# A change to a kernel

A Trainium2 kernel in Tile for eight cores. Each change is traced through the code before it is run; then its result is given, and at the end why.

## The inputs

From the reference program:

~~~python
kernel_name = 'mk_conv_seq_d2_conv_nchw512_f4ee38'
~~~

The reference program's inputs, by name, type and shape, before any split over the cores:

~~~text
x: bfloat16 [8, 512, 32, 32]
L0_conv_gn_weight: bfloat16 [512]
L0_conv_gn_bias: bfloat16 [512]
L0_conv_w_qkv: bfloat16 [1536, 512]
L0_conv_b_qkv: bfloat16 [1536]
L0_conv_w_proj: bfloat16 [512, 512]
L0_conv_b_proj: bfloat16 [512]
L1_conv_gamma: bfloat16 [512]
L1_conv_beta: bfloat16 [512]
L1_conv_q_w: bfloat16 [512, 512]
L1_conv_q_b: bfloat16 [512]
L1_conv_k_w: bfloat16 [512, 512]
L1_conv_k_b: bfloat16 [512]
L1_conv_v_w: bfloat16 [512, 512]
L1_conv_v_b: bfloat16 [512]
L1_conv_p_w: bfloat16 [512, 512]
L1_conv_p_b: bfloat16 [512]
~~~

## The kernel

This version passes the check below.

~~~python
from collections import deque
from contextlib import ExitStack
from concourse import bass, mybir
from concourse.libnrt import PhysicalAddress, logical_to_physical_core_id
from concourse.kernels.custom_comms.operand import get_peer_info
ET = mybir.EngineType
AF = mybir.ActivationFunctionType
OP = mybir.AluOpType
BF = mybir.dt.bfloat16
F32 = mybir.dt.float32
T = 1024
C = 512
def input_shard_spec():
    return {"x": (("core_a", "core_b", "hbm"), None, None, None)}
def make_identity(nc, t):
    nc.gpsimd.memset(t, 1.0)
    nc.gpsimd.affine_select(out=t, in_=t, pattern=[[-1, 128]], compare_op=OP.is_equal, fill=0.0, base=0, channel_multiplier=1)
def make_blocks(nc, t, size, value):
    n = 128 // size
    v = t.rearrange("p (g i) -> p g i", i=size)
    nc.gpsimd.memset(t, value)
    nc.gpsimd.affine_select(out=v, in_=v, pattern=[[-size, n], [0, size]], compare_op=OP.is_ge, fill=0.0, base=0, channel_multiplier=1)
    nc.gpsimd.affine_select(out=v, in_=v, pattern=[[size, n], [0, size]], compare_op=OP.is_ge, fill=0.0, base=size - 1, channel_multiplier=-1)
def kernel(tc, ins, outs):
    nc = tc.nc
    out = outs[0]
    ov = out.rearrange("b (ct p) h w -> p b ct (h w)", p=128)
    x_d = ins["x"].rearrange("b (ct p) h w -> p (b ct) (h w)", p=128)
    CH = 256
    NCH = T // CH
    with ExitStack() as es:
        const = es.enter_context(tc.tile_pool(name="const", bufs=1))
        work = es.enter_context(tc.tile_pool(name="work", bufs=1))
        pp = es.enter_context(tc.tile_pool(name="pp", bufs=2))
        pc = es.enter_context(tc.tile_pool(name="pc", bufs=2))
        small = es.enter_context(tc.tile_pool(name="small", bufs=4))
        psS = es.enter_context(tc.tile_pool(name="psS", bufs=3, space=bass.MemoryType.PSUM))
        psM = es.enter_context(tc.tile_pool(name="psM", bufs=2, space=bass.MemoryType.PSUM))
        es.enter_context(tc.manual_schedule(engines={ET.PE}))
        x = work.tile([128, 4, T], BF, name="x")
        for ct in range(4):
            (nc.sync if ct % 2 == 0 else nc.scalar).dma_start(out=x[:, ct], in_=x_d[:, ct])
        rows = const.tile([48, 128], BF, name="rows")
        nc.gpsimd.memset(rows[:], 0.0)
        bq = ins["L0_conv_b_qkv"].rearrange("(hp h2 three j) -> three hp h2 j", h2=2, three=3, j=64)
        GW, GB, BP, GAM, BET, QB, VB2, PB, BQ, BV = range(10)
        names = {GW: "L0_conv_gn_weight", GB: "L0_conv_gn_bias", BP: "L0_conv_b_proj", GAM: "L1_conv_gamma", BET: "L1_conv_beta",
                 QB: "L1_conv_q_b", VB2: "L1_conv_v_b", PB: "L1_conv_p_b"}
        for i in (GW, GB, BQ, BV, BP, GAM, BET, QB, VB2, PB):
            if i in names:
                nc.gpsimd.dma_start(out=rows[4 * i:4 * i + 4, :], in_=ins[names[i]].rearrange("(a b) -> a b", b=128))
            else:
                nc.gpsimd.dma_start(out=rows[4 * i:4 * i + 4, :].rearrange("a (h2 j) -> a h2 j", h2=2), in_=bq[0 if i == BQ else 2])
        wr = [work.tile([128, 4, C], BF, name=f"wr{k}") for k in range(3)]
        wsrc = ins["L0_conv_w_qkv"].rearrange("(hp h2 three j) c -> three h2 j hp c", h2=2, three=3, j=64)
        for k in range(3):
            for h2 in range(2):
                nc.sync.dma_start(out=wr[k][64 * h2:64 * h2 + 64], in_=wsrc[k, h2])
        def load_w(name):
            t = work.tile([128, 4, C], BF, name="r_" + name)
            nc.sync.dma_start(out=t[:], in_=ins[name].rearrange("(ot p) c -> p ot c", p=128))
            return t
        w_pr, w_p2r, w_vr, w_qr, w_kr = [load_w(n) for n in ("L0_conv_w_proj", "L1_conv_p_w", "L1_conv_v_w", "L1_conv_q_w", "L1_conv_k_w")]
        warm = const.tile([128, 1], F32, name="warm")
        nc.vector.memset(warm[:], 0.0)
        nc.scalar.activation(warm[:], warm[:], AF.Exp)
        ident = const.tile([128, 128], BF, name="ident")
        make_identity(nc, ident[:])
        m16 = const.tile([128, 128], F32, name="m16")
        make_blocks(nc, m16[:], 16, 1.0 / 16)
        m64 = const.tile([128, 128], F32, name="m64")
        make_blocks(nc, m64[:], 64, 1.0 / 64)
        ones = const.tile([128, 128], BF, name="ones")
        nc.gpsimd.memset(ones[:], 1.0)
        mhalf = const.tile([128, 4], F32, name="mhalf")
        nc.gpsimd.memset(mhalf[:], -0.5)
        orow = const.tile([1, 128], F32, name="orow")
        nc.gpsimd.memset(orow[:], 1.0)
        erow = const.tile([1, 4, 2], F32, name="erow")
        nc.gpsimd.memset(erow[:, :, 0:1], 0.0)
        nc.gpsimd.memset(erow[:, :, 1:2], 1e-5)
        vt = [work.tile([128, 8, 65], BF, name=f"vt{i}") for i in range(8)]
        for sb in range(8):
            nc.gpsimd.memset(vt[sb][:, :, 64:65], 1.0)
        def transpose_half(src, dst, half):
            ps = psM.tile([128, 2, C], BF, tag="m", name="tps")
            for i in range(2):
                ct = half * 2 + i
                for ot in range(4):
                    nc.tensor.transpose(ps[:, i, ot * 128:(ot + 1) * 128], src[:, ot, ct * 128:(ct + 1) * 128], ident[:])
            nc.vector.tensor_copy(dst[:, 2 * half:2 * half + 2], ps[:])
        def affine(st, mat, w, b, lo, hi, name):
            n = hi - lo
            g = psM.tile([128, 4, 2], F32, tag="m", name="gps")
            gf = g[:, 0:n].rearrange("p a b -> p (a b)")
            nc.tensor.matmul(gf, lhsT=orow[:], rhs=erow[:, 0:n].rearrange("p a b -> p (a b)"), start=True, stop=False)
            nc.tensor.matmul(gf, lhsT=mat[:], rhs=st[:, lo:hi].rearrange("p a b -> p (a b)"), start=False, stop=True)
            gs = small.tile([128, 4, 2], F32, name="gs")
            nc.vector.tensor_copy(gs[:, 0:n], g[:, 0:n])
            var = small.tile([128, 4], F32, name="var")
            nc.vector.tensor_tensor(var[:, 0:n], gs[:, 0:n, 0], gs[:, 0:n, 0], OP.mult)
            nc.vector.tensor_tensor(var[:, 0:n], gs[:, 0:n, 1], var[:, 0:n], OP.subtract)
            nc.vector.tensor_scalar(var[:, 0:n], in0=var[:, 0:n], scalar1=1e-5, scalar2=None, op0=OP.max)
            rs = small.tile([128, 4], F32, name="rs")
            nc.gpsimd.tensor_tensor(rs[:, 0:n], var[:, 0:n], mhalf[:, 0:n], OP.pow)
            a = small.tile([128, 4], F32, name="a_" + name)
            d = small.tile([128, 4], F32, name="d_" + name)
            nc.vector.tensor_tensor(a[:, 0:n], rs[:, 0:n], w[:, lo:hi], OP.mult)
            nc.vector.tensor_tensor(d[:, 0:n], gs[:, 0:n, 0], a[:, 0:n], OP.mult)
            nc.vector.tensor_tensor(d[:, 0:n], d[:, 0:n], b[:, lo:hi], OP.subtract)
            return a, d
        st1 = const.tile([128, 4, 2], F32, name="st1")
        junk = work.tile([128, T], BF, name="junk")
        for ct in (0, 2, 3):
            bs = small.tile([128, 2, 6], F32, name="bs")
            for k in range(2):
                nc.vector.bn_stats(bs[:, k], x[:, ct, k * 512:(k + 1) * 512])
            ag = small.tile([128, 2], F32, name="ag")
            nc.vector.bn_aggr(ag[:], bs[:].rearrange("p a b -> p (a b)"))
            nc.vector.tensor_copy(st1[:, ct, 0:1], ag[:, 0:1])
            nc.vector.scalar_tensor_tensor(st1[:, ct, 1:2], in0=ag[:, 0:1], scalar=ag[:, 0:1], in1=ag[:, 1:2], op0=OP.mult, op1=OP.add)
        nc.scalar.activation(junk[:], x[:, 1], AF.Identity, scale=1.0 / T, accum_out=st1[:, 1, 0:1])
        nc.scalar.activation(junk[:], x[:, 1], AF.Square, scale=1.0 / 32, accum_out=st1[:, 1, 1:2])
        vps = psM.tile([128, 48], BF, tag="m", name="vps")
        nc.tensor.transpose(vps[:], rows[:], ident[:48, :48])
        vec = const.tile([128, 12, 4], F32, name="vec")
        nc.vector.tensor_copy(vec[:].rearrange("p a b -> p (a b)"), vps[:])
        vecb = const.tile([128, 12, 4], BF, name="vecb")
        nc.vector.tensor_copy(vecb[:].rearrange("p a b -> p (a b)"), vps[:])
        wT = [work.tile([128, 4, C], BF, name=f"wT{k}") for k in range(3)]
        for k in range(2):
            for half in range(2):
                transpose_half(wr[k], wT[k], half)
        a1, d1 = affine(st1, m16, vec[:, GW], vec[:, GB], 0, 4, "g1")
        h = work.tile([128, 4, T], BF, name="h")
        for ct in range(4):
            nc.vector.tensor_scalar(h[:, ct], in0=x[:, ct], scalar1=a1[:, ct:ct + 1], scalar2=d1[:, ct:ct + 1], op0=OP.mult, op1=OP.subtract)
        q = [work.tile([128, T], BF, name=f"q{i}") for i in range(4)]
        k_ = [work.tile([128, T], BF, name=f"k{i}") for i in range(4)]
        aT = work.tile([128, 8, C], BF, name="aT")
        a_ = work.tile([128, 4, T], BF, name="a_")
        rl0 = const.tile([128, 16, 4], F32, name="rl0")
        def qk_half(hp, w, th):
            dst = (q if w == 0 else k_)[hp]
            ps = psM.tile([128, 512], F32, tag="m", name="qps")
            for ct in range(4):
                nc.tensor.matmul(ps[:], lhsT=wT[w][:, ct, hp * 128:(hp + 1) * 128], rhs=h[:, ct, th * 512:(th + 1) * 512], start=ct == 0, stop=ct == 3)
            if w == 1:
                nc.vector.tensor_copy(dst[:, th * 512:(th + 1) * 512], ps[:])
            else:
                nc.vector.tensor_scalar(dst[:, th * 512:(th + 1) * 512], in0=ps[:], scalar1=vec[:, BQ, hp:hp + 1], scalar2=None, op0=OP.add)
        def v_proj(sb):
            ps = psM.tile([128, 512], F32, tag="m", name="vps2")
            for ct in range(4):
                nc.tensor.matmul(ps[:], lhsT=h[:, ct, sb * 128:(sb + 1) * 128], rhs=wT[2][:, ct], start=ct == 0, stop=ct == 3)
            nc.vector.tensor_copy(vt[sb][:, :, 0:64], ps[:].rearrange("p (a b) -> p a b", b=64))
        def scores(hp, P, sb):
            for th in range(2):
                S = psS.tile([128, 2, 512], F32, tag="S", name="S")
                for e in range(2):
                    nc.tensor.matmul(S[:, e], lhsT=k_[hp][64 * e:64 * e + 64, sb * 128:(sb + 1) * 128],
                                     rhs=q[hp][64 * e:64 * e + 64, th * 512:(th + 1) * 512], start=True, stop=True)
                nc.scalar.activation(P[:, :, sb, th * 512:(th + 1) * 512], S[:], AF.Exp, scale=0.125)
        def attend(hp, P, e, half):
            head = 2 * hp + e
            ps = psM.tile([128, 4, 65], F32, tag="m", name="avps")
            for i in range(4):
                tb = half * 4 + i
                for sb in range(8):
                    nc.tensor.matmul(ps[:, i], lhsT=P[:, e, sb, tb * 128:(tb + 1) * 128], rhs=vt[sb][:, head], start=sb == 0, stop=sb == 7)
            r = rl0[:, 2 * head + half]
            nc.vector.reciprocal(r, ps[:, :, 64])
            nc.vector.tensor_tensor(aT[:, half * 4:half * 4 + 4, head * 64:head * 64 + 64], ps[:, :, 0:64],
                                    r.unsqueeze(2).broadcast_to([128, 4, 64]), OP.mult)
        def flip(hp):
            tp = psM.tile([128, T], BF, tag="m", name="atp")
            for tb in range(8):
                nc.tensor.transpose(tp[:, tb * 128:(tb + 1) * 128], aT[:, tb, hp * 128:(hp + 1) * 128], ident[:])
            nc.vector.tensor_copy(a_[:, hp], tp[:])
        wpT = work.tile([128, 4, C], BF, name="wpT")
        wp2T = work.tile([128, 4, C], BF, name="wp2T")
        M = work.tile([128, 4, C], BF, name="M", tag="wr0")
        NT = work.tile([128, 4, C], BF, name="NT", tag="wr1")
        def fold(dst, l, r, cb):
            ps = psM.tile([128, 512], F32, tag="m", name="fps")
            for ot in range(4):
                nc.tensor.matmul(ps[:], lhsT=l[:, ot, cb * 128:(cb + 1) * 128], rhs=r[:, ot], start=ot == 0, stop=ot == 3)
            nc.vector.tensor_copy(dst[:, cb], ps[:])
        b0 = const.tile([128, 4], F32, name="b0")
        b1 = const.tile([128, 4], F32, name="b1")
        ub = const.tile([128, 4], F32, name="ub")
        def carried(b, wl, col, add):
            ps = psM.tile([128, 4], F32, tag="m", name="bps")
            for ob in range(4):
                for ct in range(4):
                    nc.tensor.matmul(ps[:, ob:ob + 1], lhsT=wl[:, ct, ob * 128:(ob + 1) * 128], rhs=vecb[:, col, ct:ct + 1], start=ct == 0, stop=ct == 3)
            if add is None:
                nc.vector.tensor_copy(b[:], ps[:])
            else:
                nc.vector.tensor_tensor(b[:], ps[:], vec[:, add], OP.add)
        for w in range(2):
            for th in range(2):
                qk_half(0, w, th)
        for half in range(2):
            transpose_half(wr[2], wT[2], half)
        qk = lambda hp: [lambda w=w, th=th: qk_half(hp, w, th) for w in range(2) for th in range(2)]
        av = lambda hp: [lambda e=e, half=half: attend(hp, P[hp], e, half) for e in range(2) for half in range(2)] + [lambda: flip(hp)]
        P = [None] * 4
        fill = {
            0: qk(1) + [lambda sb=sb: v_proj(sb) for sb in range(8)],
            1: qk(2) + av(0) + [lambda half=half: transpose_half(w_pr, wpT, half) for half in range(2)],
            2: qk(3) + av(1) + [lambda half=half: transpose_half(w_p2r, wp2T, half) for half in range(2)],
            3: [lambda: carried(b0, wpT, BV, BP), lambda: carried(b1, wp2T, VB2, PB), lambda: carried(ub, w_kr, QB, None)]
               + av(2) + [lambda cb=cb: fold(M, w_qr, w_kr, cb) for cb in range(4)] + [lambda cb=cb: fold(NT, w_vr, wp2T, cb) for cb in range(4)],
        }
        for hp in range(4):
            P[hp] = pp.tile([128, 2, 8, T], BF, tag="P", name="P")
            todo, n = deque(fill[hp]), len(fill[hp])
            for sb in range(8):
                scores(hp, P[hp], sb)
                while todo and (n - len(todo)) * 8 < n * (sb + 1):
                    todo.popleft()()
        x1 = work.tile([128, 4, T], BF, name="x1")
        xb = work.tile([128, 4, T], BF, name="xb", tag="x")
        h2 = work.tile([128, 4, T], BF, name="h2", tag="h")
        u = work.tile([128, 4, T], BF, name="u", tag="aT")
        st2 = const.tile([128, 4, 2], F32, name="st2")
        pr = {}
        def proj(ob, cts):
            if ob not in pr:
                pr[ob] = psS.tile([128, T], F32, tag="S", name="pps")
            for th in range(2):
                for ct in cts:
                    nc.tensor.matmul(pr[ob][:, th * 512:(th + 1) * 512], lhsT=wpT[:, ct, ob * 128:(ob + 1) * 128],
                                     rhs=a_[:, ct, th * 512:(th + 1) * 512], start=ct == 0, stop=ct == 3)
        def finish0(ob):
            s1 = small.tile([128, 1], F32, name="s1")
            nc.vector.scalar_tensor_tensor(x1[:, ob], in0=pr[ob][:], scalar=b0[:, ob:ob + 1], in1=x[:, ob], op0=OP.add, op1=OP.add, accum_out=s1[:])
            nc.vector.tensor_scalar(st2[:, ob, 0:1], in0=s1[:], scalar1=1.0 / T, scalar2=None, op0=OP.mult)
            nc.scalar.activation(junk[:], x1[:, ob], AF.Square, scale=1.0 / 32, accum_out=st2[:, ob, 1:2])
        def norm2(ob):
            a, d = affine(st2, m64, vec[:, GAM], vec[:, BET], ob, ob + 1, "g2")
            nc.vector.tensor_scalar(h2[:, ob], in0=x1[:, ob], scalar1=a[:, 0:1], scalar2=d[:, 0:1], op0=OP.mult, op1=OP.subtract)
        attend(3, P[3], 0, 0)
        attend(3, P[3], 0, 1)
        attend(3, P[3], 1, 0)
        attend(3, P[3], 1, 1)
        proj(0, (0, 1, 2))
        flip(3)
        proj(1, (0, 1, 2))
        proj(0, (3,))
        finish0(0)
        proj(1, (3,))
        finish0(1)
        proj(2, (0, 1, 2, 3))
        finish0(2)
        norm2(0)
        proj(3, (0, 1, 2, 3))
        finish0(3)
        ut = {}
        def u_part(cb, th, cts):
            if (cb, th) not in ut:
                if cb < 3:
                    if (cb, 0) not in ut:
                        both = psS.tile([128, T], F32, tag="S", name="ups")
                        ut[cb, 0], ut[cb, 1] = both[:, 0:512], both[:, 512:1024]
                else:
                    ut[cb, th] = psM.tile([128, 512], F32, tag="m", name="ups2")[:]
            for ct in cts:
                nc.tensor.matmul(ut[cb, th], lhsT=M[:, ct, cb * 128:(cb + 1) * 128], rhs=h2[:, ct, th * 512:(th + 1) * 512], start=ct == 0, stop=ct == 3)
        norm2(1)
        u_part(0, 0, (0,)); u_part(0, 1, (0,)); u_part(1, 0, (0,)); u_part(1, 1, (0,))
        norm2(2)
        u_part(0, 0, (1,)); u_part(0, 1, (1,)); u_part(1, 0, (1,)); u_part(1, 1, (1,))
        u_part(0, 0, (2,)); u_part(0, 1, (2,)); u_part(1, 0, (2,)); u_part(1, 1, (2,))
        norm2(3)
        u_part(2, 0, (0, 1, 2)); u_part(2, 1, (0, 1, 2))
        u_part(3, 0, (0, 1, 2)); u_part(3, 1, (0, 1, 2))
        for cb in range(4):
            for th in range(2):
                u_part(cb, th, (3,))
                if (cb + th) % 2 == 0:
                    nc.scalar.activation(u[:, cb, th * 512:(th + 1) * 512], ut[cb, th], AF.Identity, bias=ub[:, cb:cb + 1])
                else:
                    nc.vector.tensor_scalar(u[:, cb, th * 512:(th + 1) * 512], in0=ut[cb, th], scalar1=ub[:, cb:cb + 1], scalar2=None, op0=OP.add)
        vn = [work.tile([128, C], BF, name=f"vn{i}", tag=f"vt{i}") for i in range(8)]
        def vn_proj(sb):
            ps = psM.tile([128, 512], F32, tag="m", name="nps")
            for ct in range(4):
                nc.tensor.matmul(ps[:], lhsT=h2[:, ct, sb * 128:(sb + 1) * 128], rhs=NT[:, ct], start=ct == 0, stop=ct == 3)
            nc.vector.tensor_copy(vn[sb][:], ps[:])
        scale2 = float(C) ** -0.5
        grp = T // CH
        def scores1(ci):
            Pc = pc.tile([128, 8, CH], BF, tag="Pc", name="Pc")
            for sg in range(8 // grp):
                S = psS.tile([128, grp, CH], F32, tag="S", name="S1")
                for i in range(grp):
                    sb = sg * grp + i
                    for ct in range(4):
                        nc.tensor.matmul(S[:, i], lhsT=h2[:, ct, sb * 128:(sb + 1) * 128], rhs=u[:, ct, ci * CH:(ci + 1) * CH], start=ct == 0, stop=ct == 3)
                nc.scalar.activation(Pc[:, sg * grp:(sg + 1) * grp], S[:], AF.Exp, scale=scale2)
            return Pc
        recv = [pp.tile([128, NCH // 2, 8, 4, CH], BF, tag="P", name="recv") for _ in range(2)]
        pieces = [(ci, 0, 4) for ci in range(NCH - 1)] + [(NCH - 1, ob, ob + 1) for ob in range(4)]
        cc = es.enter_context(tc.collective(replica_groups=[list(range(8))], shared_outs=[r[:] for r in recv], sems=len(pieces)))
        ys = [work.tile([128, 4, CH], BF, name=f"y{ci}", tag=f"q{ci}") for ci in range(NCH)]
        def send(pi):
            ci, o0, o1 = pieces[pi]
            rv = recv[ci // 2][:, ci % 2]
            y = ys[ci]
            cols = slice(ci * CH, (ci + 1) * CH)
            for arm in tc.SwitchCoreId([ET.Pool, ET.SP], n=128):
                rank = arm.logical % 8
                PA = lambda l: PhysicalAddress.from_phys(logical_to_physical_core_id(l, arm.node_id_4), node_id=arm.node_id_4)
                dst = PA(arm.logical - rank)
                if rank:
                    p = get_peer_info(arm.pa, dst)
                    cc.remote_dma(rv[:, rank, o0:o1], y[:, o0:o1], remote_sem=cc.sems[pi], pid=p.peer_pid, routing_id=p.peer_routing_id, dma_engine_mask=p.peer_dma_mask)
                else:
                    if pi == 0:
                        cc.wait_entry_barrier(synchronizes=[])
                    tot = sum(get_peer_info(PA(arm.logical + j), dst).peer_dma_mask.bit_count() for j in range(1, 8))
                    cc.wait_inc(cc.sems[pi], tot, acquire=[rv[:, :, o0:o1]])
                    nc.sync.dma_start(out=ov[:, 0, o0:o1, cols], in_=y[:, o0:o1])
                    if o1 - o0 == 4:
                        for ob in range(4):
                            nc.sync.dma_start(out=ov[:, 1:8, ob, cols], in_=rv[:, 1:8, ob])
                    else:
                        nc.sync.dma_start(out=ov[:, 1:8, o0, cols], in_=rv[:, 1:8, o0])
        def attend1(ci, Pc):
            lp = psM.tile([128, CH], F32, tag="m", name="lps")
            for sb in range(8):
                nc.tensor.matmul(lp[:], lhsT=ones[:], rhs=Pc[:, sb], start=sb == 0, stop=sb == 7)
            rl = small.tile([128, CH], F32, name="rl", bufs=2)
            nc.vector.reciprocal(rl[:], lp[:])
            for ob in range(4):
                ps = psM.tile([128, CH], F32, tag="m", name="ops")
                for sb in range(8):
                    nc.tensor.matmul(ps[:], lhsT=vn[sb][:, ob * 128:(ob + 1) * 128], rhs=Pc[:, sb], start=sb == 0, stop=sb == 7)
                tmp = small.tile([128, CH], BF, name="tmp")
                nc.vector.tensor_tensor(tmp[:], ps[:], rl[:], OP.mult)
                nc.vector.tensor_tensor(ys[ci][:, ob], tmp[:], xb[:, ob, ci * CH:(ci + 1) * CH], OP.add)
                if ci == NCH - 1:
                    send(ci + ob)
            if ci < NCH - 1:
                send(ci)
        for sb in range(4):
            vn_proj(sb)
        Pc = [scores1(0)]
        for sb in range(4, 8):
            vn_proj(sb)
        for ob in range(4):
            nc.vector.tensor_scalar(xb[:, ob], in0=x1[:, ob], scalar1=b1[:, ob:ob + 1], scalar2=None, op0=OP.add)
        for ci in range(NCH):
            if ci + 1 < NCH:
                Pc.append(scores1(ci + 1))
            attend1(ci, Pc[ci])
~~~

## The check

Each version is built for the chip and then run in the instruction-level simulator with its race detector on. The run must end, and the outputs must be finite and agree with the reference within bounds. A version can fail by a data race, a semaphore race, a deadlock, NaN or inf, wrong values, a read of memory that it has not written, or a refusal by the build. The simulator fills memory that was never written with NaN and refuses most reads of bytes that still belong to an earlier tile. Tile gives a tile its slot at its first write; tiles of one tag take their slots in the order in which the code first writes them, while other ready work may be reordered; a deadlock over slots is found when the kernel is built. The race detector takes semaphore waits and drains, with what follows from them, as order. Queue order serves between TensorE's matmuls and transposes, except in the row-tile case below; on another engine it does not order a compute instruction's write after an earlier compute instruction's read, whatever the distance. It also counts as data races, when nothing orders them, two engines on one PSUM bank and 32-partition quadrant, reads included; two matmuls from different row tiles of one tiling mode into one bank and quadrant; and two Pool instructions in which different Q7 cores both read or both write the same 16 partitions, the cores being counted from each operand's start partition. A wait on an engine's compute instruction covers its earlier compute instructions. Most reads of SBUF or PSUM bytes last written under another tensor's name are refused, padding included.

## Change 1, to the kernel above

~~~diff
--- before.py
+++ after.py
@@ -11,7 +11,8 @@
 T = 1024
 C = 512
 def input_shard_spec():
-    return {"x": (("core_a", "core_b", "hbm"), None, None, None)}
+    eight = ("core_a", "core_b", "hbm")
+    return {"x": (eight, None, None, None), "L1_conv_k_w": (None, eight), "L1_conv_p_w": (eight, None)}
 def make_identity(nc, t):
     nc.gpsimd.memset(t, 1.0)
     nc.gpsimd.affine_select(out=t, in_=t, pattern=[[-1, 128]], compare_op=OP.is_equal, fill=0.0, base=0, channel_multiplier=1)
@@ -40,74 +41,92 @@
         x = work.tile([128, 4, T], BF, name="x")
         for ct in range(4):
             (nc.sync if ct % 2 == 0 else nc.scalar).dma_start(out=x[:, ct], in_=x_d[:, ct])
-        rows = const.tile([48, 128], BF, name="rows")
-        nc.gpsimd.memset(rows[:], 0.0)
         bq = ins["L0_conv_b_qkv"].rearrange("(hp h2 three j) -> three hp h2 j", h2=2, three=3, j=64)
-        GW, GB, BP, GAM, BET, QB, VB2, PB, BQ, BV = range(10)
+        GW, GB, BQ, BP, GAM, BET, QB, VB2, PB, BV = range(10)
         names = {GW: "L0_conv_gn_weight", GB: "L0_conv_gn_bias", BP: "L0_conv_b_proj", GAM: "L1_conv_gamma", BET: "L1_conv_beta",
                  QB: "L1_conv_q_b", VB2: "L1_conv_v_b", PB: "L1_conv_p_b"}
-        for i in (GW, GB, BQ, BV, BP, GAM, BET, QB, VB2, PB):
+        rows_a = const.tile([12, 128], BF, name="rows_a")
+        rows_b = const.tile([28, 128], BF, name="rows_b")
+        def load_vec(eng, i):
+            dst = rows_a[4 * i:4 * i + 4, :] if i < 3 else rows_b[4 * i - 12:4 * i - 8, :]
             if i in names:
-                nc.gpsimd.dma_start(out=rows[4 * i:4 * i + 4, :], in_=ins[names[i]].rearrange("(a b) -> a b", b=128))
+                eng.dma_start(out=dst, in_=ins[names[i]].rearrange("(a b) -> a b", b=128))
             else:
-                nc.gpsimd.dma_start(out=rows[4 * i:4 * i + 4, :].rearrange("a (h2 j) -> a h2 j", h2=2), in_=bq[0 if i == BQ else 2])
+                eng.dma_start(out=dst.rearrange("a (h2 j) -> a h2 j", h2=2), in_=bq[0 if i == BQ else 2])
+        for i in (GW, GB, BQ):
+            load_vec(nc.scalar, i)
         wr = [work.tile([128, 4, C], BF, name=f"wr{k}") for k in range(3)]
         wsrc = ins["L0_conv_w_qkv"].rearrange("(hp h2 three j) c -> three h2 j hp c", h2=2, three=3, j=64)
         for k in range(3):
             for h2 in range(2):
                 nc.sync.dma_start(out=wr[k][64 * h2:64 * h2 + 64], in_=wsrc[k, h2])
+        wks = work.tile([128, 4, 64], BF, name="wks")
+        wps = work.tile([64, C], BF, name="wps")
         def load_w(name):
             t = work.tile([128, 4, C], BF, name="r_" + name)
             nc.sync.dma_start(out=t[:], in_=ins[name].rearrange("(ot p) c -> p ot c", p=128))
             return t
-        w_pr, w_p2r, w_vr, w_qr, w_kr = [load_w(n) for n in ("L0_conv_w_proj", "L1_conv_p_w", "L1_conv_v_w", "L1_conv_q_w", "L1_conv_k_w")]
-        warm = const.tile([128, 1], F32, name="warm")
+        w_qr = load_w("L1_conv_q_w")
+        nc.sync.dma_start(out=wks[:], in_=ins["L1_conv_k_w"].rearrange("(ot p) c -> p ot c", p=128))
+        nc.sync.dma_start(out=wps[:], in_=ins["L1_conv_p_w"][:, :])
+        w_vr = load_w("L1_conv_v_w")
+        w_pr = load_w("L0_conv_w_proj")
+        warm = const.tile([128, 512], BF, name="warm")
         nc.vector.memset(warm[:], 0.0)
-        nc.scalar.activation(warm[:], warm[:], AF.Exp)
+        warmx = const.tile([128, 1], F32, name="warmx")
+        nc.scalar.activation(warmx[:], warm[:, 0:1], AF.Exp)
         ident = const.tile([128, 128], BF, name="ident")
         make_identity(nc, ident[:])
         m16 = const.tile([128, 128], F32, name="m16")
         make_blocks(nc, m16[:], 16, 1.0 / 16)
-        m64 = const.tile([128, 128], F32, name="m64")
-        make_blocks(nc, m64[:], 64, 1.0 / 64)
-        ones = const.tile([128, 128], BF, name="ones")
-        nc.gpsimd.memset(ones[:], 1.0)
-        mhalf = const.tile([128, 4], F32, name="mhalf")
-        nc.gpsimd.memset(mhalf[:], -0.5)
         orow = const.tile([1, 128], F32, name="orow")
         nc.gpsimd.memset(orow[:], 1.0)
         erow = const.tile([1, 4, 2], F32, name="erow")
         nc.gpsimd.memset(erow[:, :, 0:1], 0.0)
         nc.gpsimd.memset(erow[:, :, 1:2], 1e-5)
+        for i in (BET, GAM, QB, VB2, BV, BP, PB):
+            load_vec(nc.gpsimd, i)
+        m64 = const.tile([128, 128], F32, name="m64")
+        make_blocks(nc, m64[:], 64, 1.0 / 64)
+        m64m = const.tile([128, 128], F32, name="m64m")
+        nc.gpsimd.tensor_scalar(m64m[:], in0=m64[:], scalar1=1.0 / T, scalar2=None, op0=OP.mult)
+        m64n = const.tile([128, 128], F32, name="m64n")
+        nc.gpsimd.tensor_scalar(m64n[:], in0=m64[:], scalar1=-1.0 / T, scalar2=None, op0=OP.mult)
+        ones = const.tile([128, 128], BF, name="ones")
+        nc.gpsimd.memset(ones[:], 1.0)
+        mine = const.tile([128, 640], BF, name="mine")
+        nc.gpsimd.memset(mine[:, 512:640], 0.0)
         vt = [work.tile([128, 8, 65], BF, name=f"vt{i}") for i in range(8)]
         for sb in range(8):
             nc.gpsimd.memset(vt[sb][:, :, 64:65], 1.0)
-        def transpose_half(src, dst, half):
-            ps = psM.tile([128, 2, C], BF, tag="m", name="tps")
-            for i in range(2):
-                ct = half * 2 + i
-                for ot in range(4):
-                    nc.tensor.transpose(ps[:, i, ot * 128:(ot + 1) * 128], src[:, ot, ct * 128:(ct + 1) * 128], ident[:])
-            nc.vector.tensor_copy(dst[:, 2 * half:2 * half + 2], ps[:])
-        def affine(st, mat, w, b, lo, hi, name):
-            n = hi - lo
+        wps_t = psM.tile([128, 512], F32, tag="m", name="warmps")
+        for i in range(9):
+            nc.tensor.matmul(wps_t[:], lhsT=warm[:, 0:128], rhs=warm[:], start=True, stop=True)
+        def flip_w(src, dst, ot, act=False):
+            ps = psM.tile([128, 4, 128], BF, tag="m", name="tps")
+            for ct in range(4):
+                nc.tensor.transpose(ps[:, ct], src[:, ot, ct * 128:(ct + 1) * 128], ident[:])
+            if act:
+                nc.scalar.copy(dst[:, :, ot * 128:(ot + 1) * 128], ps[:])
+            else:
+                nc.vector.tensor_copy(dst[:, :, ot * 128:(ot + 1) * 128], ps[:])
+        def affine(st, w, b):
             g = psM.tile([128, 4, 2], F32, tag="m", name="gps")
-            gf = g[:, 0:n].rearrange("p a b -> p (a b)")
-            nc.tensor.matmul(gf, lhsT=orow[:], rhs=erow[:, 0:n].rearrange("p a b -> p (a b)"), start=True, stop=False)
-            nc.tensor.matmul(gf, lhsT=mat[:], rhs=st[:, lo:hi].rearrange("p a b -> p (a b)"), start=False, stop=True)
+            gf = g[:].rearrange("p a b -> p (a b)")
+            nc.tensor.matmul(gf, lhsT=orow[:], rhs=erow[:].rearrange("p a b -> p (a b)"), start=True, stop=False)
+            nc.tensor.matmul(gf, lhsT=m16[:], rhs=st[:].rearrange("p a b -> p (a b)"), start=False, stop=True)
             gs = small.tile([128, 4, 2], F32, name="gs")
-            nc.vector.tensor_copy(gs[:, 0:n], g[:, 0:n])
+            nc.vector.tensor_copy(gs[:], g[:])
             var = small.tile([128, 4], F32, name="var")
-            nc.vector.tensor_tensor(var[:, 0:n], gs[:, 0:n, 0], gs[:, 0:n, 0], OP.mult)
-            nc.vector.tensor_tensor(var[:, 0:n], gs[:, 0:n, 1], var[:, 0:n], OP.subtract)
-            nc.vector.tensor_scalar(var[:, 0:n], in0=var[:, 0:n], scalar1=1e-5, scalar2=None, op0=OP.max)
+            nc.vector.tensor_tensor(var[:], gs[:, :, 0], gs[:, :, 0], OP.mult)
+            nc.vector.tensor_tensor(var[:], gs[:, :, 1], var[:], OP.subtract)
             rs = small.tile([128, 4], F32, name="rs")
-            nc.gpsimd.tensor_tensor(rs[:, 0:n], var[:, 0:n], mhalf[:, 0:n], OP.pow)
-            a = small.tile([128, 4], F32, name="a_" + name)
-            d = small.tile([128, 4], F32, name="d_" + name)
-            nc.vector.tensor_tensor(a[:, 0:n], rs[:, 0:n], w[:, lo:hi], OP.mult)
-            nc.vector.tensor_tensor(d[:, 0:n], gs[:, 0:n, 0], a[:, 0:n], OP.mult)
-            nc.vector.tensor_tensor(d[:, 0:n], d[:, 0:n], b[:, lo:hi], OP.subtract)
+            nc.gpsimd.tensor_scalar(rs[:], in0=var[:], scalar1=1e-5, scalar2=-0.5, op0=OP.max, op1=OP.pow)
+            a = small.tile([128, 4], F32, name="a_g1")
+            d = small.tile([128, 4], F32, name="d_g1")
+            nc.vector.tensor_tensor(a[:], rs[:], w, OP.mult)
+            nc.vector.tensor_tensor(d[:], gs[:, :, 0], a[:], OP.mult)
+            nc.vector.tensor_tensor(d[:], d[:], b, OP.subtract)
             return a, d
         st1 = const.tile([128, 4, 2], F32, name="st1")
         junk = work.tile([128, T], BF, name="junk")
@@ -121,17 +140,14 @@
             nc.vector.scalar_tensor_tensor(st1[:, ct, 1:2], in0=ag[:, 0:1], scalar=ag[:, 0:1], in1=ag[:, 1:2], op0=OP.mult, op1=OP.add)
         nc.scalar.activation(junk[:], x[:, 1], AF.Identity, scale=1.0 / T, accum_out=st1[:, 1, 0:1])
         nc.scalar.activation(junk[:], x[:, 1], AF.Square, scale=1.0 / 32, accum_out=st1[:, 1, 1:2])
-        vps = psM.tile([128, 48], BF, tag="m", name="vps")
-        nc.tensor.transpose(vps[:], rows[:], ident[:48, :48])
-        vec = const.tile([128, 12, 4], F32, name="vec")
-        nc.vector.tensor_copy(vec[:].rearrange("p a b -> p (a b)"), vps[:])
-        vecb = const.tile([128, 12, 4], BF, name="vecb")
-        nc.vector.tensor_copy(vecb[:].rearrange("p a b -> p (a b)"), vps[:])
+        va = const.tile([128, 3, 4], F32, name="va")
+        vps = psM.tile([128, 12], BF, tag="m", name="vps")
+        nc.tensor.transpose(vps[:], rows_a[:], ident[:12, :12])
+        nc.vector.tensor_copy(va[:].rearrange("p a b -> p (a b)"), vps[:])
         wT = [work.tile([128, 4, C], BF, name=f"wT{k}") for k in range(3)]
-        for k in range(2):
-            for half in range(2):
-                transpose_half(wr[k], wT[k], half)
-        a1, d1 = affine(st1, m16, vec[:, GW], vec[:, GB], 0, 4, "g1")
+        a1, d1 = affine(st1, va[:, GW], va[:, GB])
+        flip_w(wr[0], wT[0], 0, act=True)
+        flip_w(wr[1], wT[1], 0, act=True)
         h = work.tile([128, 4, T], BF, name="h")
         for ct in range(4):
             nc.vector.tensor_scalar(h[:, ct], in0=x[:, ct], scalar1=a1[:, ct:ct + 1], scalar2=d1[:, ct:ct + 1], op0=OP.mult, op1=OP.subtract)
@@ -148,7 +164,7 @@
             if w == 1:
                 nc.vector.tensor_copy(dst[:, th * 512:(th + 1) * 512], ps[:])
             else:
-                nc.vector.tensor_scalar(dst[:, th * 512:(th + 1) * 512], in0=ps[:], scalar1=vec[:, BQ, hp:hp + 1], scalar2=None, op0=OP.add)
+                nc.vector.tensor_scalar(dst[:, th * 512:(th + 1) * 512], in0=ps[:], scalar1=va[:, BQ, hp:hp + 1], scalar2=None, op0=OP.add)
         def v_proj(sb):
             ps = psM.tile([128, 512], F32, tag="m", name="vps2")
             for ct in range(4):
@@ -178,40 +194,73 @@
                 nc.tensor.transpose(tp[:, tb * 128:(tb + 1) * 128], aT[:, tb, hp * 128:(hp + 1) * 128], ident[:])
             nc.vector.tensor_copy(a_[:, hp], tp[:])
         wpT = work.tile([128, 4, C], BF, name="wpT")
-        wp2T = work.tile([128, 4, C], BF, name="wp2T")
-        M = work.tile([128, 4, C], BF, name="M", tag="wr0")
-        NT = work.tile([128, 4, C], BF, name="NT", tag="wr1")
-        def fold(dst, l, r, cb):
-            ps = psM.tile([128, 512], F32, tag="m", name="fps")
-            for ot in range(4):
-                nc.tensor.matmul(ps[:], lhsT=l[:, ot, cb * 128:(cb + 1) * 128], rhs=r[:, ot], start=ot == 0, stop=ot == 3)
-            nc.vector.tensor_copy(dst[:, cb], ps[:])
+        every = work.tile([128, 8, 640], BF, name="every")
+        vec = const.tile([128, 7, 4], F32, name="vec")
+        vecb = const.tile([128, 7, 4], BF, name="vecb")
+        raw = const.tile([128, 2, 4, 64], BF, name="raw")
+        wpsT = const.tile([128, 4, 64], BF, name="wpsT")
+        def vectors():
+            ps = psM.tile([128, 28], BF, tag="m", name="vps2")
+            nc.tensor.transpose(ps[:], rows_b[:], ident[:28, :28])
+            nc.vector.tensor_copy(vec[:].rearrange("p a b -> p (a b)"), ps[:])
+            nc.vector.tensor_copy(vecb[:].rearrange("p a b -> p (a b)"), ps[:])
+        def col(i):
+            return vec[:, i - 3]
+        def colb(i, ct):
+            return vecb[:, i - 3, ct:ct + 1]
+        def flip_p():
+            ps = psM.tile([128, 4, 64], BF, tag="m", name="pps")
+            for mt in range(4):
+                nc.tensor.transpose(ps[:, mt], wps[:, mt * 128:(mt + 1) * 128], ident[:64, :64])
+            nc.vector.tensor_copy(wpsT[:], ps[:])
+        def fold(i, l, r):
+            ps = psM.tile([128, 4, 64], F32, tag="m", name="fps")
+            for cb in range(4):
+                for ot in range(4):
+                    nc.tensor.matmul(ps[:, cb], lhsT=l[:, ot, cb * 128:(cb + 1) * 128], rhs=r[:, ot], start=ot == 0, stop=ot == 3)
+            nc.vector.tensor_copy(raw[:, i], ps[:])
+            nc.vector.tensor_tensor(mine[:, 256 * i:256 * i + 256].rearrange("p (a b) -> p a b", b=64), ps[:],
+                                    col(GAM).unsqueeze(2).broadcast_to([128, 4, 64]), OP.mult)
+        def fold_bias():
+            ps = psM.tile([1, 2, 64], F32, tag="m", name="rps")
+            for i, (b, w) in enumerate(((QB, wks), (VB2, wpsT))):
+                for ct in range(4):
+                    nc.tensor.matmul(ps[:, i], lhsT=colb(b, ct), rhs=w[:, ct], start=ct == 0, stop=False)
+                for ct in range(4):
+                    nc.tensor.matmul(ps[:, i], lhsT=colb(BET, ct), rhs=raw[:, i, ct], start=False, stop=ct == 3)
+            nc.vector.tensor_copy(mine[0:1, 512:640], ps[:].rearrange("p a b -> p (a b)"))
+        def gather():
+            with tc.collective(replica_groups=[list(range(8))], shared_outs=[every[:]], sems=1) as cg:
+                cg.remote_dma_broadcast_einops(every[:], mine[:], remote_sem=cg.sems[0], repeat="R p f -> S p R f")
+                cg.wait_inc(cg.sems[0], 16, acquire=[every[:]])
         b0 = const.tile([128, 4], F32, name="b0")
         b1 = const.tile([128, 4], F32, name="b1")
         ub = const.tile([128, 4], F32, name="ub")
-        def carried(b, wl, col, add):
+        def carried():
             ps = psM.tile([128, 4], F32, tag="m", name="bps")
             for ob in range(4):
                 for ct in range(4):
-                    nc.tensor.matmul(ps[:, ob:ob + 1], lhsT=wl[:, ct, ob * 128:(ob + 1) * 128], rhs=vecb[:, col, ct:ct + 1], start=ct == 0, stop=ct == 3)
-            if add is None:
-                nc.vector.tensor_copy(b[:], ps[:])
-            else:
-                nc.vector.tensor_tensor(b[:], ps[:], vec[:, add], OP.add)
+                    nc.tensor.matmul(ps[:, ob:ob + 1], lhsT=wpT[:, ct, ob * 128:(ob + 1) * 128], rhs=colb(BV, ct), start=ct == 0, stop=ct == 3)
+            nc.vector.tensor_tensor(b0[:], ps[:], col(BP), OP.add)
+        def gathered_bias():
+            ps = psM.tile([128, 2, 4], F32, tag="m", name="gbps")
+            for i in range(2):
+                for cb in range(4):
+                    nc.tensor.matmul(ps[:, i, cb:cb + 1], lhsT=every[0:1, 2 * cb:2 * cb + 2, 512 + 64 * i:576 + 64 * i], rhs=ones[0:1, 0:1], start=True, stop=True)
+            nc.vector.tensor_tensor(ub[:], ps[:, 0], col(GAM), OP.mult)
+            nc.vector.tensor_tensor(b1[:], ps[:, 1], col(PB), OP.add)
         for w in range(2):
             for th in range(2):
                 qk_half(0, w, th)
-        for half in range(2):
-            transpose_half(wr[2], wT[2], half)
         qk = lambda hp: [lambda w=w, th=th: qk_half(hp, w, th) for w in range(2) for th in range(2)]
         av = lambda hp: [lambda e=e, half=half: attend(hp, P[hp], e, half) for e in range(2) for half in range(2)] + [lambda: flip(hp)]
         P = [None] * 4
+        fw = lambda k, ots: [lambda ot=ot: flip_w(wr[k], wT[k], ot) for ot in ots]
         fill = {
-            0: qk(1) + [lambda sb=sb: v_proj(sb) for sb in range(8)],
-            1: qk(2) + av(0) + [lambda half=half: transpose_half(w_pr, wpT, half) for half in range(2)],
-            2: qk(3) + av(1) + [lambda half=half: transpose_half(w_p2r, wp2T, half) for half in range(2)],
-            3: [lambda: carried(b0, wpT, BV, BP), lambda: carried(b1, wp2T, VB2, PB), lambda: carried(ub, w_kr, QB, None)]
-               + av(2) + [lambda cb=cb: fold(M, w_qr, w_kr, cb) for cb in range(4)] + [lambda cb=cb: fold(NT, w_vr, wp2T, cb) for cb in range(4)],
+            0: fw(0, (1,)) + fw(1, (1,)) + qk(1) + fw(2, range(4)) + [lambda sb=sb: v_proj(sb) for sb in range(8)],
+            1: av(0) + fw(0, (2, 3)) + fw(1, (2, 3)) + qk(2) + [vectors, flip_p, lambda: fold(0, w_qr, wks), lambda: fold(1, w_vr, wpsT), fold_bias, gather],
+            2: av(1) + qk(3) + [lambda ot=ot: flip_w(w_pr, wpT, ot) for ot in range(4)],
+            3: [carried, gathered_bias] + av(2),
         }
         for hp in range(4):
             P[hp] = pp.tile([128, 2, 8, T], BF, tag="P", name="P")
@@ -224,7 +273,8 @@
         xb = work.tile([128, 4, T], BF, name="xb", tag="x")
         h2 = work.tile([128, 4, T], BF, name="h2", tag="h")
         u = work.tile([128, 4, T], BF, name="u", tag="aT")
-        st2 = const.tile([128, 4, 2], F32, name="st2")
+        sA = const.tile([128, 4, 2], F32, name="sA")
+        sB = const.tile([128, 4, 2], F32, name="sB")
         pr = {}
         def proj(ob, cts):
             if ob not in pr:
@@ -234,13 +284,28 @@
                     nc.tensor.matmul(pr[ob][:, th * 512:(th + 1) * 512], lhsT=wpT[:, ct, ob * 128:(ob + 1) * 128],
                                      rhs=a_[:, ct, th * 512:(th + 1) * 512], start=ct == 0, stop=ct == 3)
         def finish0(ob):
-            s1 = small.tile([128, 1], F32, name="s1")
-            nc.vector.scalar_tensor_tensor(x1[:, ob], in0=pr[ob][:], scalar=b0[:, ob:ob + 1], in1=x[:, ob], op0=OP.add, op1=OP.add, accum_out=s1[:])
-            nc.vector.tensor_scalar(st2[:, ob, 0:1], in0=s1[:], scalar1=1.0 / T, scalar2=None, op0=OP.mult)
-            nc.scalar.activation(junk[:], x1[:, ob], AF.Square, scale=1.0 / 32, accum_out=st2[:, ob, 1:2])
-        def norm2(ob):
-            a, d = affine(st2, m64, vec[:, GAM], vec[:, BET], ob, ob + 1, "g2")
-            nc.vector.tensor_scalar(h2[:, ob], in0=x1[:, ob], scalar1=a[:, 0:1], scalar2=d[:, 0:1], op0=OP.mult, op1=OP.subtract)
+            for th in range(2):
+                cols = slice(th * 512, (th + 1) * 512)
+                nc.vector.scalar_tensor_tensor(x1[:, ob, cols], in0=pr[ob][:, cols], scalar=b0[:, ob:ob + 1], in1=x[:, ob, cols], op0=OP.add, op1=OP.add, accum_out=sA[:, ob, th:th + 1])
+                nc.scalar.activation(junk[:, cols], x1[:, ob, cols], AF.Square, scale=1.0 / 32, accum_out=sB[:, ob, th:th + 1])
+        gp = {}
+        def stats2(ob):
+            g = psM.tile([128, 3], F32, tag="m", name="gps2")
+            for c, mat in ((0, m64m), (2, m64n)):
+                for th in range(2):
+                    nc.tensor.matmul(g[:, c:c + 1], lhsT=mat[:], rhs=sA[:, ob, th:th + 1], start=th == 0, stop=th == 1)
+            nc.tensor.matmul(g[:, 1:2], lhsT=orow[:], rhs=erow[:, 0, 1:2], start=True, stop=False)
+            for th in range(2):
+                nc.tensor.matmul(g[:, 1:2], lhsT=m64[:], rhs=sB[:, ob, th:th + 1], start=False, stop=th == 1)
+            gs = small.tile([128, 3], F32, name="gs2")
+            nc.vector.tensor_copy(gs[:], g[:])
+            var = small.tile([128, 1], F32, name="var2")
+            nc.vector.scalar_tensor_tensor(var[:], in0=gs[:, 0:1], scalar=gs[:, 2:3], in1=gs[:, 1:2], op0=OP.mult, op1=OP.add)
+            rs = small.tile([128, 1], F32, name="rs2")
+            nc.gpsimd.tensor_scalar(rs[:], in0=var[:], scalar1=1e-5, scalar2=-0.5, op0=OP.max, op1=OP.pow)
+            for th in range(2):
+                cols = slice(th * 512, (th + 1) * 512)
+                nc.vector.tensor_scalar(h2[:, ob, cols], in0=x1[:, ob, cols], scalar1=gs[:, 0:1], scalar2=rs[:], op0=OP.subtract, op1=OP.mult)
         attend(3, P[3], 0, 0)
         attend(3, P[3], 0, 1)
         attend(3, P[3], 1, 0)
@@ -254,9 +319,10 @@
         finish0(1)
         proj(2, (0, 1, 2, 3))
         finish0(2)
-        norm2(0)
+        stats2(0)
         proj(3, (0, 1, 2, 3))
         finish0(3)
+        stats2(1)
         ut = {}
         def u_part(cb, th, cts):
             if (cb, th) not in ut:
@@ -267,27 +333,31 @@
                 else:
                     ut[cb, th] = psM.tile([128, 512], F32, tag="m", name="ups2")[:]
             for ct in cts:
-                nc.tensor.matmul(ut[cb, th], lhsT=M[:, ct, cb * 128:(cb + 1) * 128], rhs=h2[:, ct, th * 512:(th + 1) * 512], start=ct == 0, stop=ct == 3)
-        norm2(1)
-        u_part(0, 0, (0,)); u_part(0, 1, (0,)); u_part(1, 0, (0,)); u_part(1, 1, (0,))
-        norm2(2)
-        u_part(0, 0, (1,)); u_part(0, 1, (1,)); u_part(1, 0, (1,)); u_part(1, 1, (1,))
-        u_part(0, 0, (2,)); u_part(0, 1, (2,)); u_part(1, 0, (2,)); u_part(1, 1, (2,))
-        norm2(3)
-        u_part(2, 0, (0, 1, 2)); u_part(2, 1, (0, 1, 2))
-        u_part(3, 0, (0, 1, 2)); u_part(3, 1, (0, 1, 2))
+                nc.tensor.matmul(ut[cb, th], lhsT=every[:, 2 * cb:2 * cb + 2, ct * 64:ct * 64 + 64], rhs=h2[:, ct, th * 512:(th + 1) * 512], start=ct == 0, stop=ct == 3)
+        def u_all(cbs, cts):
+            for cb in cbs:
+                for th in range(2):
+                    u_part(cb, th, cts)
+        u_all((0,), (0,))
+        stats2(2)
+        u_all((1,), (0,))
+        u_all((0, 1), (1,))
+        stats2(3)
+        u_all((0, 1), (2,))
+        u_all((2,), (0, 1, 2))
+        u_all((3,), (0, 1, 2))
         for cb in range(4):
             for th in range(2):
                 u_part(cb, th, (3,))
                 if (cb + th) % 2 == 0:
-                    nc.scalar.activation(u[:, cb, th * 512:(th + 1) * 512], ut[cb, th], AF.Identity, bias=ub[:, cb:cb + 1])
+                    nc.scalar.activation(u[:, cb, th * 512:(th + 1) * 512], ut[cb, th], AF.Identity, bias=ub[:, cb:cb + 1], scale=col(GAM)[:, cb:cb + 1])
                 else:
-                    nc.vector.tensor_scalar(u[:, cb, th * 512:(th + 1) * 512], in0=ut[cb, th], scalar1=ub[:, cb:cb + 1], scalar2=None, op0=OP.add)
+                    nc.vector.tensor_scalar(u[:, cb, th * 512:(th + 1) * 512], in0=ut[cb, th], scalar1=col(GAM)[:, cb:cb + 1], scalar2=ub[:, cb:cb + 1], op0=OP.mult, op1=OP.add)
         vn = [work.tile([128, C], BF, name=f"vn{i}", tag=f"vt{i}") for i in range(8)]
         def vn_proj(sb):
             ps = psM.tile([128, 512], F32, tag="m", name="nps")
             for ct in range(4):
-                nc.tensor.matmul(ps[:], lhsT=h2[:, ct, sb * 128:(sb + 1) * 128], rhs=NT[:, ct], start=ct == 0, stop=ct == 3)
+                nc.tensor.matmul(ps[:], lhsT=h2[:, ct, sb * 128:(sb + 1) * 128], rhs=every[:, :, 256 + ct * 64:320 + ct * 64], start=ct == 0, stop=ct == 3)
             nc.vector.tensor_copy(vn[sb][:], ps[:])
         scale2 = float(C) ** -0.5
         grp = T // CH
@@ -302,7 +372,7 @@
                 nc.scalar.activation(Pc[:, sg * grp:(sg + 1) * grp], S[:], AF.Exp, scale=scale2)
             return Pc
         recv = [pp.tile([128, NCH // 2, 8, 4, CH], BF, tag="P", name="recv") for _ in range(2)]
-        pieces = [(ci, 0, 4) for ci in range(NCH - 1)] + [(NCH - 1, ob, ob + 1) for ob in range(4)]
+        pieces = [(0, 0, 4), (1, 0, 4), (2, 0, 2), (2, 2, 4)] + [(3, ob, ob + 1) for ob in range(4)]
         cc = es.enter_context(tc.collective(replica_groups=[list(range(8))], shared_outs=[r[:] for r in recv], sems=len(pieces)))
         ys = [work.tile([128, 4, CH], BF, name=f"y{ci}", tag=f"q{ci}") for ci in range(NCH)]
         def send(pi):
@@ -328,12 +398,14 @@
                             nc.sync.dma_start(out=ov[:, 1:8, ob, cols], in_=rv[:, 1:8, ob])
                     else:
                         nc.sync.dma_start(out=ov[:, 1:8, o0, cols], in_=rv[:, 1:8, o0])
-        def attend1(ci, Pc):
-            lp = psM.tile([128, CH], F32, tag="m", name="lps")
+        def rowsum1(Pc):
+            lp = psS.tile([128, CH], F32, tag="S", name="lps")
             for sb in range(8):
                 nc.tensor.matmul(lp[:], lhsT=ones[:], rhs=Pc[:, sb], start=sb == 0, stop=sb == 7)
             rl = small.tile([128, CH], F32, name="rl", bufs=2)
             nc.vector.reciprocal(rl[:], lp[:])
+            return rl
+        def attend1(ci, Pc, rl):
             for ob in range(4):
                 ps = psM.tile([128, CH], F32, tag="m", name="ops")
                 for sb in range(8):
@@ -341,18 +413,19 @@
                 tmp = small.tile([128, CH], BF, name="tmp")
                 nc.vector.tensor_tensor(tmp[:], ps[:], rl[:], OP.mult)
                 nc.vector.tensor_tensor(ys[ci][:, ob], tmp[:], xb[:, ob, ci * CH:(ci + 1) * CH], OP.add)
-                if ci == NCH - 1:
-                    send(ci + ob)
-            if ci < NCH - 1:
-                send(ci)
+                for pi, (c, _, o1) in enumerate(pieces):
+                    if c == ci and o1 == ob + 1:
+                        send(pi)
         for sb in range(4):
             vn_proj(sb)
         Pc = [scores1(0)]
         for sb in range(4, 8):
             vn_proj(sb)
+        rl = [rowsum1(Pc[0])]
         for ob in range(4):
             nc.vector.tensor_scalar(xb[:, ob], in0=x1[:, ob], scalar1=b1[:, ob:ob + 1], scalar2=None, op0=OP.add)
         for ci in range(NCH):
             if ci + 1 < NCH:
                 Pc.append(scores1(ci + 1))
-            attend1(ci, Pc[ci])
+                rl.append(rowsum1(Pc[-1]))
+            attend1(ci, Pc[ci], rl[ci])
~~~

### Trace

1. The diff, in order.
- `input_shard_spec`: k_w sharded on columns ([512,64] per core), p_w on rows ([64,512] per core).
- Loads: `rows` splits into `rows_a` [12,128] and `rows_b` [28,128]; index constants are renumbered; `wks`, `wps` replace two full weights.
- Constants: `warm` widens, and `warmx`, `m64m`, `m64n`, `mine` [128,640] are added. Nine warm matmuls go to tag "m".
- `transpose_half` becomes `flip_w`; `affine` serves only the first norm.
- `every` [128,8,640], `raw`, `wpsT`, a sharded `fold`, `fold_bias`, `gather` (a collective, one semaphore), `gathered_bias`; the fill lists change.
- `finish0`/`stats2` work in halves with `sA`, `sB`; h2 loses gamma and beta.
- `u_part`, `vn_proj` read `every`; u is scaled by gamma.
- `pieces` changes, still 8 semaphores from `sems=len(pieces)` (was 7); `rowsum1` moves `lps` to tag "S"; the send loop is rewritten.

2. Do the vector indices still match? BP..BV are 3..9, so `rows_b` rows 4*i-12 run 0..27, and `vec[:, i - 3]` runs 0..6. GW, GB, BQ are 0..2 in `va`. All 12 and 28 rows are loaded before the transposes. Closed.

3. Are all bytes of `mine` written before the send? `fold(0)` writes 0:256, `fold(1)` 256:512, the Pool memset 512:640 on all partitions, and `fold_bias` rewrites row 0 there. Yes.

4. Is the algebra right? Rank r holds `every[p, r, 64*ct+j]` = gamma·M[128ct+p, 64r+j]. For cb=0 `every[:, 0:2, ct*64:ct*64+64]` gives columns 0..127, and cb=3 gives ranks 6,7, columns 384..511. `raw` without gamma is contracted with BET, plus QB with `wks`; `ub` multiplies that by gamma, and u also takes gamma as scale. For the second half, `wpsT[:, mt]` holds p_w[64r+j, 128mt+p], so `fold(1, ...)` yields the NT columns, and `b1` adds PB to VB2 and BET terms. `vn_proj` reads 8×64=512 columns. Values agree.

5. PSUM groups: can one `start` spoil another? In `stats2`, column 0's group ends before column 2's starts, then column 1's. The Trainium skill's PSUM page says `first_mm` clears bits and not data, so finished columns stay. `fold`, `fold_bias` and `gathered_bias` also run groups one after another. Closed. The variance is gs0·gs2+gs1 = -mean²+E[x²]+1e-5, and the two halves' accumulators are summed by the matmuls.

6. Do the fills consume before production? Fill 0 flips ot=1 of wT0 and wT1 before `qk(1)`, and all of wT2 before `v_proj`. Fill 1 flips ots 2,3 before `qk(2)`, and the folds follow `flip_p`. Fill 2 flips w_pr after `qk(3)`; `carried` reads wpT in fill 3. `gather` precedes `gathered_bias`. In order.

7. PSUM slots: psS is 3×2 banks, psM 2×1, 8 in total. `stats2(3)` comes before `u_all((3,), ...)` takes both "m" slots; the u evacuations free them before `vn_proj`. Tag "S": `u_all((2,), ...)` needs the slot of pr[3], freed by `finish0(3)` earlier. `lps` in "S" is freed by its reciprocal. No cycle.

8. SBUF space in bytes, tiles padded to 32. pp 65536, pc 8192. work: x 8192, wr 12288, three full weights 12288, vt 8320, junk 2048, wT 12288, h 8192, q and k 16384, aT and a_ 16384, wpT 4096, every 10240, x1 8192, wks and wps 1536; sum 120448. const: about 8192 (warm 1024, four masks 2048, mine 1280, raw 1024, the rest small). small: rl 2048, tmp 2048, others 1408; sum 5504. Total 207872 against about 212,800. It fits.

9. New operands: the Pool `tensor_scalar` reads and writes SBUF only; `nc.scalar.copy` reads PSUM into SBUF; the `every` lhsT has K=1 and M=128 in `gathered_bias`, with a partition-0 start matching `ones[0:1, 0:1]`. Legal. The waited count 16 in `gather` depends on how the broadcast increments, which the printed lines do not show.

10. The send loop, by hand. `pieces` = (0,0,4), (1,0,4), (2,0,2), (2,2,4), (3,0,1), (3,1,2), (3,2,3), (3,3,4). For ci=0, o1=4 matches at ob=3: send(0). For ci=2, o1=2 matches at ob=1: send(2); ob=3: send(3). For ci=3 each ob sends 4..7. Each y block is complete before its send. Piece 0 is still the first, so the entry barrier stays at `pi == 0`.

11. Does rank 0 store everything that it receives? Its own part goes by `ov[:, 0, o0:o1, cols]`, whole for any width. For peers there are two arms: `if o1 - o0 == 4:` loops over all four ob, while the else arm runs `nc.sync.dma_start(out=ov[:, 1:8, o0, cols], in_=rv[:, 1:8, o0])`. Those lines are unchanged. For pi=2 the width is 2, so the else arm runs and stores ob=0 only; for pi=3 it stores ob=2 only. Before the change the widths were only 4 and 1, and both arms were complete.

12. Is there another writer for ob=1 and ob=3 of chunk 2? `cols` is 512:768 for ci=2. Every store to `ov` lies in `send`; pieces 0, 1 and 4..7 use columns 0:256, 256:512 and 768:1024. So batches 1..7, channels 128..255 and 384..511, positions 512..767 of the output are written by nobody. The data arrives in `recv[1][:, 0, 1:8, 1]` and `[..., 3]` and stays there.

13. Weighing. The missing stores are certain on every schedule. Memory never written is NaN in the simulator, and no kernel instruction reads those bytes, so the run can end and the NaN shows up in the output on core 0. The gather's count and its barriers are the remaining uncertainty and show no fault in the printed lines. The forecast is NaN in the output from the two-block pieces of chunk 2.

Verdict before the run: it produces NaN or inf (chance of passing: 3 in 100).

### Result

The version was refused by the build.

~~~text
AssertionError: tensor_scalar on nc.gpsimd: op0=max and op1=pow must each be one of bypass, add, subtract, mult, max, min, is_equal, is_gt, is_ge, is_le, is_lt, the Pool engine's TENSOR_SCALAR op set (neuron-cc: NCC_IXCG966 "Instruction engine check failed (Pool)"; a bit-vector op pair is a Vector-engine-only form there, NCC_IBIR766). not_equal and the bit-vector ops run on nc.vector.tensor_scalar; divide, pow, mod and abs_max on neither engine's tensor_scalar
~~~

## Trying a fix

The message refuses `tensor_scalar` on `nc.gpsimd` with op0=max and op1=pow: pow is outside the Pool engine's set and is allowed on neither engine's `tensor_scalar`. Change 1 fused the clamp and the power this way twice, for `rs` in `affine` and in `stats2`. The multiplies that make `m64m` and `m64n` are in the set. A repair can supply the power by the form that passed before: a Vector `tensor_scalar` for max, then a Pool `tensor_tensor` with `mhalf`, whose constant must return. Moving the fused line to Vector would not help. Steps 11 and 12 also found that the two-block pieces of chunk 2 store only their first block; one loop over `range(o0, o1)` stores all blocks for every width.

~~~diff
--- before.py
+++ after.py
@@ -85,4 +85,6 @@
         nc.gpsimd.memset(erow[:, :, 0:1], 0.0)
         nc.gpsimd.memset(erow[:, :, 1:2], 1e-5)
+        mhalf = const.tile([128, 4], F32, name="mhalf")
+        nc.gpsimd.memset(mhalf[:], -0.5)
         for i in (BET, GAM, QB, VB2, BV, BP, PB):
             load_vec(nc.gpsimd, i)
@@ -121,6 +123,7 @@
             nc.vector.tensor_tensor(var[:], gs[:, :, 0], gs[:, :, 0], OP.mult)
             nc.vector.tensor_tensor(var[:], gs[:, :, 1], var[:], OP.subtract)
+            nc.vector.tensor_scalar(var[:], in0=var[:], scalar1=1e-5, scalar2=None, op0=OP.max)
             rs = small.tile([128, 4], F32, name="rs")
-            nc.gpsimd.tensor_scalar(rs[:], in0=var[:], scalar1=1e-5, scalar2=-0.5, op0=OP.max, op1=OP.pow)
+            nc.gpsimd.tensor_tensor(rs[:], var[:], mhalf[:], OP.pow)
             a = small.tile([128, 4], F32, name="a_g1")
             d = small.tile([128, 4], F32, name="d_g1")
@@ -302,6 +305,7 @@
             var = small.tile([128, 1], F32, name="var2")
             nc.vector.scalar_tensor_tensor(var[:], in0=gs[:, 0:1], scalar=gs[:, 2:3], in1=gs[:, 1:2], op0=OP.mult, op1=OP.add)
+            nc.vector.tensor_scalar(var[:], in0=var[:], scalar1=1e-5, scalar2=None, op0=OP.max)
             rs = small.tile([128, 1], F32, name="rs2")
-            nc.gpsimd.tensor_scalar(rs[:], in0=var[:], scalar1=1e-5, scalar2=-0.5, op0=OP.max, op1=OP.pow)
+            nc.gpsimd.tensor_tensor(rs[:], var[:], mhalf[:, 0:1], OP.pow)
             for th in range(2):
                 cols = slice(th * 512, (th + 1) * 512)
@@ -394,9 +398,6 @@
                     cc.wait_inc(cc.sems[pi], tot, acquire=[rv[:, :, o0:o1]])
                     nc.sync.dma_start(out=ov[:, 0, o0:o1, cols], in_=y[:, o0:o1])
-                    if o1 - o0 == 4:
-                        for ob in range(4):
-                            nc.sync.dma_start(out=ov[:, 1:8, ob, cols], in_=rv[:, 1:8, ob])
-                    else:
-                        nc.sync.dma_start(out=ov[:, 1:8, o0, cols], in_=rv[:, 1:8, o0])
+                    for ob in range(o0, o1):
+                        nc.sync.dma_start(out=ov[:, 1:8, ob, cols], in_=rv[:, 1:8, ob])
         def rowsum1(Pc):
             lp = psS.tile([128, CH], F32, tag="S", name="lps")
~~~

Both fused lines are gone, and the split form is the one that the passing kernel used. `mhalf` adds 32 bytes to the 207872 of step 8, still under about 212,800. The store loop now covers both blocks of pieces 2 and 3 and leaves the other widths unchanged. The main risk is a fault that the refusal hid, likely in the new `gather`, whose 16 matches eight senders adding 2 each, or in a new operand form. A pass is more likely than not. Chance of passing: 72 in 100.

The patched version was refused by the build.

~~~text
AssertionError: matmul: the stationary operand (lhsT) lowers to [[5120, 1], [640, 2], [1, 64]], which must be a [K, M] pattern with exactly one free dimension (got 3 dims including the partition dim); slice or rearrange lhsT so its free dims merge (the compiler back end: "RHS AP can only have one free dimension")
~~~

### A second try, on top of the first

The run shows that the first fault is gone: the `pow` refusal no longer appears, and another fault that it hid now shows. The new message refuses an `lhsT` of [[5120, 1], [640, 2], [1, 64]]. The row is 8*640 = 5120, so this is `every`; one partition, two ranks 640 apart and 64 columns each make it the operand in `gathered_bias`. `u_part` has the same two free dimensions with 128 partitions. The ranks' pieces cannot merge at step 640. A repair can lay them side by side after the gather. Vector copies into `M`, `NT` and `rowb`, on the freed slots of `wr0`, `wr1` and `wr2`, do so without changing the collective. `NT` is likely not required, but gives `vn_proj` a flat 512-column operand too.

~~~diff
--- before.py
+++ after.py
@@ -199,4 +199,7 @@
         wpT = work.tile([128, 4, C], BF, name="wpT")
         every = work.tile([128, 8, 640], BF, name="every")
+        M = work.tile([128, 4, C], BF, name="M", tag="wr0")
+        NT = work.tile([128, 4, C], BF, name="NT", tag="wr1")
+        rowb = work.tile([1, 2, C], BF, name="rowb", tag="wr2")
         vec = const.tile([128, 7, 4], F32, name="vec")
         vecb = const.tile([128, 7, 4], BF, name="vecb")
@@ -247,8 +250,12 @@
             nc.vector.tensor_tensor(b0[:], ps[:], col(BP), OP.add)
         def gathered_bias():
+            for i, t in enumerate((M, NT)):
+                nc.vector.tensor_copy(rowb[:, i].rearrange("p (r j) -> p r j", j=64), every[0:1, :, 512 + 64 * i:576 + 64 * i])
+                for ct in range(4):
+                    nc.vector.tensor_copy(t[:, ct].rearrange("p (r j) -> p r j", j=64), every[:, :, 256 * i + 64 * ct:256 * i + 64 * ct + 64])
             ps = psM.tile([128, 2, 4], F32, tag="m", name="gbps")
             for i in range(2):
                 for cb in range(4):
-                    nc.tensor.matmul(ps[:, i, cb:cb + 1], lhsT=every[0:1, 2 * cb:2 * cb + 2, 512 + 64 * i:576 + 64 * i], rhs=ones[0:1, 0:1], start=True, stop=True)
+                    nc.tensor.matmul(ps[:, i, cb:cb + 1], lhsT=rowb[:, i, cb * 128:(cb + 1) * 128], rhs=ones[0:1, 0:1], start=True, stop=True)
             nc.vector.tensor_tensor(ub[:], ps[:, 0], col(GAM), OP.mult)
             nc.vector.tensor_tensor(b1[:], ps[:, 1], col(PB), OP.add)
@@ -338,5 +345,5 @@
                     ut[cb, th] = psM.tile([128, 512], F32, tag="m", name="ups2")[:]
             for ct in cts:
-                nc.tensor.matmul(ut[cb, th], lhsT=every[:, 2 * cb:2 * cb + 2, ct * 64:ct * 64 + 64], rhs=h2[:, ct, th * 512:(th + 1) * 512], start=ct == 0, stop=ct == 3)
+                nc.tensor.matmul(ut[cb, th], lhsT=M[:, ct, cb * 128:(cb + 1) * 128], rhs=h2[:, ct, th * 512:(th + 1) * 512], start=ct == 0, stop=ct == 3)
         def u_all(cbs, cts):
             for cb in cbs:
@@ -362,5 +369,5 @@
             ps = psM.tile([128, 512], F32, tag="m", name="nps")
             for ct in range(4):
-                nc.tensor.matmul(ps[:], lhsT=h2[:, ct, sb * 128:(sb + 1) * 128], rhs=every[:, :, 256 + ct * 64:320 + ct * 64], start=ct == 0, stop=ct == 3)
+                nc.tensor.matmul(ps[:], lhsT=h2[:, ct, sb * 128:(sb + 1) * 128], rhs=NT[:, ct], start=ct == 0, stop=ct == 3)
             nc.vector.tensor_copy(vn[sb][:], ps[:])
         scale2 = float(C) ** -0.5
~~~

Every stationary operand now has one free dimension, and `M` and `NT` are read exactly as in the passing kernel. The copies keep column 64*r+j from rank r. Their slots are free by fill 3, because `wr[0]` and `wr[1]` are last read in fill 1 and `wr[2]` in fill 0, so no space is added. What remains is whether the gather itself, its ordering and its count run cleanly, which no run has shown yet; a pass is likelier than not. Chance of passing: 70 in 100.

The patched version passed the check.

The pass confirms the split power, the rank pieces laid flat and the new store loop together; no hunk was tested alone, and the patched version was not run on a chip. The patch cures the faults for the check. It keeps the sharded folds and the gather, but gives up reading `every` directly, for ten Vector copies. Two 64-column matmuls per block may be another way, which no run has tried.

## Why change 1 failed

The rule that decides the first fault comes from the build's message: a Pool `tensor_scalar` takes only the listed operations. Before the change the clamp was a `nc.vector.tensor_scalar` with `OP.max`, and the power was a `nc.gpsimd.tensor_tensor` against `mhalf`, which the change deleted.

The second rule, also from the build, is that a stationary operand, outside `perf_mode=DoubleRow`, has one partition dimension and, once its free dimensions have merged, exactly one free dimension. Two slices of more than one element each, with step 1 inside, merge only where the second begins at the element after the first ends. `M` met this before the change, because each block of 128 columns was contiguous in a row of 512. In `every` each rank's 64 columns are followed by the rest of its 640.

A third fault never reached a run alone: the store loop has to cover every block from `o0` to `o1`.

On a chip. The build refuses this version, so no program exists and nothing reaches a chip.

The trace in hindsight. Step 9 went wrong twice. It cleared the new Pool instructions with "the Pool `tensor_scalar` reads and writes SBUF only", which checks the memory and never the operations. The removed lines gave the warning: they kept `pow` in a `tensor_tensor` with a constant tile built only for it, and the clamp on the Vector engine. It also called the `every` lhsT legal from "K=1 and M=128", a count of elements that leaves out their strides. Step 4 worked out which columns the `u_part` slice holds, and likewise did not ask whether they lie in one run.

Step 9 left the count of 16 open; a `repeat=` push adds 2 per sender, which makes 16 from eight cores for a destination that is not Shared. The patched version keeps that count and passed.

Steps 11 and 12 found a real further fault: for batches 1 to 7 a two-block piece stores only its first block. The patched version mends it with `for ob in range(o0, o1)`. The NaN predicted from it was not seen in a run, since the build's refusal comes before it.

Step 1 says "still 8 semaphores", but `len(pieces)` rises from 7 to 8, as its own bracket shows.

Step 8 says padded to 32 bytes but counts `vt` as 8320; eight tiles of 1056 make 8448, so its total becomes 208000, and 208032 with `mhalf`, still under about 212,800.

To carry over. When a change fuses operations or moves one to another instruction form, check each `op0` and `op1` against what that engine accepts in that form, besides the operand's memory; here `pow` was accepted in Pool's `tensor_tensor` and refused in `tensor_scalar`. When an operand moves to a new tile layout, write out its steps and counts too: the right number of columns is not enough for an `lhsT`, whose free dimensions, outside `perf_mode=DoubleRow`, have to merge into one.
